# A change to a kernel

A Trainium2 kernel in raw Bass. Each change is traced through the code before it is run; then its result is given, and at the end why.

## The inputs

From the reference program:

~~~python
kernel_name = 'mk_flamingo_gated_d1_seqx_r4_f62d6f'
~~~

The reference program's inputs, by name, type and shape:

~~~text
x: float32 [16, 100, 512]
ctx_2048: float32 [16, 361, 512]
mask_BxS2_bf1: bool [16, 361]
g_xattn: float32 [1]
g_ffn: float32 [1]
L0_xattn_Wq: float32 [512, 512]
L0_xattn_Wk: float32 [512, 128]
L0_xattn_Wv: float32 [512, 128]
L0_xattn_Wo: float32 [512, 512]
L0_ffn_w_gate: float32 [2048, 512]
L0_ffn_w_up: float32 [2048, 512]
L0_ffn_w_down: float32 [512, 2048]
L0_ffn_ln_weight: float32 [2048]
~~~

## The kernel

This version passes the check below. Parts that the changes do not touch are left out, as marked.

~~~python
from contextlib import ExitStack
import concourse.bass as bass
from concourse import mybir
F32 = mybir.dt.float32
F32R = mybir.dt.float32r
BF16 = mybir.dt.bfloat16
U8 = mybir.dt.uint8
U16 = mybir.dt.uint16
ALU = mybir.AluOpType
ACT = mybir.ActivationFunctionType
AX_X = mybir.AxisListType.X
P = 128
B, SQ, D = 16, 100, 512
SK = 361
SKP = SK + 1
CT_BUFS = 3
G, HPG, DH = 4, 4, 32
H = G * HPG
HQ = HPG * SQ
C = D // P
CTW = C * SK + 1
F = 2048
FC = F // P
NJ = F // 512
T = B * SQ
NT, TAIL = T // P, T % P
KT = 121
KT_AT = [0, 120, 240]
KT_USED = [120, 120, 121]
UNITS = len(KT_AT) * G
PAIRS = H // 2
ROWS_S = 3 * DH + 5
ROWS = ROWS_S + 2
XG = 4
WCH = 3 * C
QCH = 1024
QN = WCH * F // QCH
MASKED = float(2 ** 100)
ROUND = float(1.5 * 2 ** 23)
MIDDLE = 2 ** 14
LN_EPS, Q_EPS, RMS_EPS = 1e-5, 1e-5, 1e-6
ABS_EARLY = 5
# ... lines 43 to 50 stand in the diff
O_TILES = (2, 3, 4, B)
BEHIND = {0: [("t", 2, 4)],
          1: [("t", 2, 5), ("turn", 1, 0), ("t", 2, 6)],
          2: [("t", 2, 7)],
          3: [("t", 2, 8), ("pv", 2, 0), ("t", 2, 9)],
          4: [],
          5: [("t", 2, 10), ("t", 2, 11), ("pv", 2, 1), ("t", 1, 0), ("t", 1, 1)],
          6: [],
          7: [("t", 1, 2), ("pv", 2, 2), ("t", 1, 3)]}
def flamingo_block(nc, x, ctx_t, mask, gates, wq, wk, wv, wo, w_ffn, ln_w, alibi_q, alibi_k, eye, out):
    base = (nc.sbuf_base + 31) // 32 * 32
    place = [base]
    def at(offset, name, shape, dt):
        return nc.alloc_sbuf_tensor_at(name, shape, dt, offset=offset)
    def size(shape, dt):
        n = 2 if dt == BF16 else 4
        for s in shape[1:]:
            n *= s
        return (n + 31) // 32 * 32
    def new(name, shape, dt):
        t = at(place[0], name, shape, dt)
        place[0] += size(shape, dt)
        return t
    def over(start, *specs):
        got = []
        for name, shape, dt in specs:
            got.append(at(start, name, shape, dt))
            start += size(shape, dt)
        return got, start
    ident = new("ident", [P, P], F32)
    small = new("small", [P, 224], F32)
    ones_keys = new("ones_keys", [P, DH], F32)
    ones_all = new("ones_all", [P, P], F32)
    r_w = place[0]
    w_q = new("w_q", [P, WCH, F], BF16)
    r_o = place[0]
    o_t = new("o_t", [P, HPG, T], F32)
    r_v = place[0]
    v_all = new("v_all", [KT, B, 3 * P], F32)
    r_c = place[0]
    ct = [new(f"ct{i}", [P, CTW], F32) for i in range(CT_BUFS)]
    cth0 = new("cth0", [P, CTW], F32R)
    ctl0 = new("ctl0", [P, CTW], F32R)
    wk_f = new("wk_f", [P, C, P], F32)
    wv_f = new("wv_f", [P, C, P], F32)
    wk_h = new("wk_h", [P, C, P], F32R)
    wk_l = new("wk_l", [P, C, P], F32R)
# ... lines 98 to 106 stand in the diff
    cth, ctl = [cth0, cth1], [ctl0, ctl1]
    end_a = place[0]
    (wq_f, wq_h, wq_l, xh1, abs_a0, abs_a1), e = over(
        r_w, ("wq_f", [P, C, D], F32), ("wq_h", [P, C, D], F32R), ("wq_l", [P, C, D], F32R),
        ("xh1", [P, C, HQ], F32R), ("abs_a0", [P, F], F32), ("abs_a1", [P, F], F32))
    assert e <= r_o
    (k_all,), e = over(r_w, ("k_all", [P, B, 2, SKP], F32R))
    assert e <= r_o
    qhl, e = over(r_o, *((f"qhl{i}", [P, XG, 2, HQ], F32R) for i in range(2)))
    assert e <= r_v
    abs_b = [over(r_o + i * size([P, XG, 2, HQ], F32R), (f"abs_b{i}", [P, F], F32))[0][0] for i in range(2)]
    abs_bufs = [abs_a0, abs_a1, *abs_b]
    (xl0, xl1, xt0), e = over(r_v, ("xl0", [P, C, HQ], F32R), ("xl1", [P, C, HQ], F32R), ("xt0", [SQ, XG, D], F32))
    assert e <= r_c
    (xh0, xt1), r_x = over(r_p, ("xh0", [P, C, HQ], F32R), ("xt1", [SQ, XG, D], F32))
    assert r_x <= end_a
    xh, xl = [xh0, xh1], [xl0, xl1]
    xt = [xt0, xt1]
    nm_q = new("nm_q", [SQ, 2 * H], F32R)
    nm_t = new("nm_t", [2 * H, SQ], F32R)
# ... lines 127 to 133 stand in the diff
    (mask_u, mask_r), e = over(e, ("mask_u", [B, SK], U8), ("mask_r", [B, SK], F32R))
# ... lines 135 to 150 stand in the diff
        ("ob0", [P, D], F32), ("ob1", [P, D], F32), ("sq_junk", [P, F // 2], F32),
        ("y_int", [P, F], BF16), ("lnw_halves", [P, F // 2], F32), ("yq_halves", [P, 8, P], BF16))
    assert e <= end_all
    xq = [xq0, xq1]
    xb, x1, silu_g, z, ob = [xb0, xb1], [x1_0, x1_1], [act0, act1], [z0, z1], [ob0, ob1]
    used = [0]
    def cols(n):
        used[0] += n
        assert used[0] <= small.shape[1]
        return small[:, used[0] - n:used[0]]
    gate_in, gate_t = cols(2), cols(2)
    minus_half, minus_round = cols(1), cols(1)
    round_mid, minus_mid = cols(1), cols(1)
    round_up = cols(1)
    bn6 = [cols(6 * XG) for _ in range(2)]
    mv = [cols(2 * XG) for _ in range(2)]
    var_eps = [cols(XG) for _ in range(2)]
    rstd = [cols(XG) for _ in range(2)]
    w_abs = cols(WCH)
    w_sum, w_mean, w_scale = cols(3), cols(3), cols(3)
    f_bn, f_mv, f_ve, f_rstd = cols(6), cols(2), cols(1), cols(1)
    f_am, f_amc, f_inv, f_s = cols(1), cols(1), cols(1), cols(1)
    f_cg, f_c, f_c2 = [cols(1), cols(1)], [cols(1), cols(1)], [cols(1), cols(1)]
    f_ssq, f_zmax = cols(2), cols(2)
    f_cc, f_var, f_r, f_f, f_zm, f_ym, f_yi = (cols(1) for _ in range(7))
    f_half = cols(2)
    f_qs, f_dq = [cols(1), cols(1)], [cols(1), cols(1)]
    w_g, w_u, w_dg = cols(1), cols(1), cols(1)
    q_scratch = nc.dram_tensor("q_scratch", [B, 2, P, HQ], F32, kind="Internal").ap()
    m_scratch = nc.dram_tensor("m_scratch", [B, SK], F32, kind="Internal").ap()
    x_rows = x.rearrange("b q d -> (b q) d")
    out_rows = out.rearrange("b q d -> (b q) d")
    ctx = ExitStack()
    with ctx:
        def psum(name, shape):
            return ctx.enter_context(nc.psum_tensor(name, shape, F32))
        def sem(name):
            return ctx.enter_context(nc.semaphore(name))
        bank = [psum(f"bank{i}", [P, 512]) for i in range(4)]
        wide = [psum(f"wide{i}", [P, 2, 512]) for i in range(2)]
        bank4 = [wide[0][:, 0, :], wide[0][:, 1, :], wide[1][:, 0, :], wide[1][:, 1, :]]
        pool_passed, dve_passed = sem("pool_passed"), sem("dve_passed")
        const_in = sem("const_in")
        wq_in, wkv_in = sem("wq_in"), sem("wkv_in")
        wo_in = sem("wo_in")
        consts_set = sem("consts_set")
# ... lines 197 to 203 stand in the diff
        wk_high, wk_low = sem("wk_high"), sem("wk_low")
        wo_high, wo_low = sem("wo_high"), sem("wo_low")
        x_in = [sem(f"x_in{i}") for i in range(2)]
        x_first = [sem(f"x_first{i}") for i in range(XG)]
        bn_done, mv_done, var_set, rstd_set = sem("bn_done"), sem("mv_done"), sem("var_set"), sem("rstd_set")
        xn_ready, xt_done = sem("xn_ready"), sem("xt_done")
        xh_ready, xl_ready = sem("xh_ready"), sem("xl_ready")
        q_done, qh_ready, ql_ready = sem("q_done"), sem("qh_ready"), sem("ql_ready")
        q_stored = [sem(f"q_stored{i}") for i in range(2)]
        abs_loaded = [sem(f"abs_loaded{i}") for i in range(4)]
        abs_done = sem("abs_done")
        wstat = sem("wstat")
        w_total = sem("w_total")
        w_scale_set = sem("w_scale_set")
        quant_loaded = [sem(f"quant_loaded{i}") for i in range(2)]
        quant_step, quant_done = sem("quant_step"), sem("quant_done")
        ct_in = [sem(f"ct_in{i}") for i in range(CT_BUFS)]
        cth_ready, ctl_ready = sem("cth_ready"), sem("ctl_ready")
        k_done, v_done, v_ready = sem("k_done"), sem("v_done"), sem("v_ready")
        kh_ready, kl_ready = sem("kh_ready"), sem("kl_ready")
        qk_in = [sem(f"qk_in{i}") for i in range(SLOTS)]
        s_done, s_maxed = sem("s_done"), sem("s_maxed")
        nm_split, nm_turned, nm_ready, nm_in = sem("nm_split"), sem("nm_turned"), sem("nm_ready"), sem("nm_in")
        st_done, exp_done = sem("st_done"), sem("exp_done")
        pv_done, o_ready = sem("pv_done"), sem("o_ready")
# ... lines 229 to 234 left out
        halves_whole, halves_turned = sem("halves_whole"), sem("halves_turned")
        xb_in = [sem(f"xb_in{i}") for i in range(2)]
        oh_ready, ol_ready, wo_done = sem("oh_ready"), sem("ol_ready"), sem("wo_done")
        x1_ready, ln_step, f_rstd_set = sem("x1_ready"), sem("ln_step"), sem("f_rstd_set")
        xd_ready, scale_step, scales_ready, c_ready = sem("xd_ready"), sem("scale_step"), sem("scales_ready"), sem("c_ready")
        ident_set = sem("ident_set")
        xq_rounded, first_turned, first_ready = sem("xq_rounded"), sem("first_turned"), sem("first_ready")
        x_whole, xq_turned = sem("x_whole"), sem("xq_turned")
        gu_done, silu_done, h_done = sem("gu_done"), sem("silu_done"), sem("h_done")
        sq_done, z_done, zmax_done = sem("sq_done"), sem("z_done"), sem("zmax_done")
        rms_step, rms_sum_set, rms_var_set, rms_set = sem("rms_step"), sem("rms_sum_set"), sem("rms_var_set"), sem("rms_set")
        qs_ready, dq_ready = sem("qs_ready"), sem("dq_ready")
        x1_kept = sem("x1_kept")
        y_rounded = sem("y_rounded")
        y_whole = [sem(f"y_whole{n}") for n in range(2)]
        y_turned = [sem(f"y_turned{n}") for n in range(2)]
        down_done, out_ready = sem("down_done"), sem("out_ready")
        out_stored = [sem(f"out_stored{i}") for i in range(2)]
        def pairs_loop(eng, first, count, step):
            with eng.Fori(0, count // 2) as i:
                for j in range(2):
                    step(i * 2 + (first + j), (first + j) % 2, i + (first + j) // 2)
        def abs_buffer(n):
            return n % 2 if n < ABS_EARLY else 2 + (n - ABS_EARLY) % 2
        def abs_count(n):
            return (n if n < ABS_EARLY else n - ABS_EARLY) // 2 + 1
# ... lines 261 to 267 stand in the diff
            pairs_loop(eng, 3, 6, step)
            for t, rows in ((9, (P, P, P)), (10, (P, P, TAIL)), (11, (P, P, 0))):
                step(t, t % 2, t // 2, *rows)
        block = ctx.enter_context(nc.Block())
        @block.sync
        def _(sp):
            def load_x(s):
                if s >= 2:
                    sp.wait_ge(xt_done, (s - 1) * C)
                sp.dma_start(xt[s % 2][:, :, :], x[s * XG:(s + 1) * XG].rearrange("b q d -> q b d")).then_inc(x_in[s % 2], 16)
            for k in range(XG):
                sp.dma_start(xt[0][:, k, :], x[k]).then_inc(x_first[k], 16)
            for dst, src in ((ident[:, :], eye), (gate_in, gates.rearrange("(a n) -> a n", a=1).broadcast_to([P, 2])),
                             (aq_f[96:101, :, :], alibi_q), (ak_f[96:103, :, :], alibi_k), (mask_u[:, :], mask)):
                sp.dma_start(dst, src).then_inc(const_in, 16)
            sp.dma_start(wq_f[:, :, :], wq).then_inc(wq_in, 16)
            load_x(1)
            for dst, src in ((wk_f, wk), (wv_f, wv)):
                for a in range(C):
                    sp.dma_start(dst[32 * a:32 * a + 32, :, :], src[:, a, :].rearrange("(i c) n -> i c n", c=C)).then_inc(wkv_in, 16)
            load_x(2)
            load_x(3)
            sp.wait_ge(mask_set, 1)
            sp.dma_start(m_scratch, mask_r[:, :].bitcast(F32)).then_inc(mask_stored, 16)
            def store_q(s):
                sp.wait_ge(qh_ready, (s + 1) * HPG)
                sp.wait_ge(ql_ready, (s + 1) * HPG)
                for k in range(XG):
                    sp.dma_start(q_scratch[s * XG + k].rearrange("t p n -> p t n"),
                                 qhl[s % 2][:, k, :, :].bitcast(F32)).then_inc(q_stored[s % 2], 16)
            def load_ct(b):
                if b >= CT_BUFS:
                    sp.wait_ge(v_done, b - CT_BUFS + 1)
                    sp.wait_ge(ctl_ready, b - CT_BUFS + 1)
                sp.dma_start(ct[b % CT_BUFS][:, 0:C * SK], ctx_t[b].rearrange("(p c) s -> p (c s)", p=P)).then_inc(ct_in[b % CT_BUFS], 16)
            for s in range(B // XG):
                store_q(s)
                if s == 0:
                    sp.wait_ge(pads_set, 1)
                if s < CT_BUFS:
                    load_ct(s)
            def store_max(b):
                sp.wait_ge(nm_ready, b + 1)
                for part in range(2):
                    sp.dma_start(qs[b % SLOTS][ROWS_S + part:ROWS_S + part + 1, :, :].bitcast(F32).rearrange("p g (h q) -> p (g h) q", h=HPG),
                                 nm_t[H * part:H * part + H, :].bitcast(F32)).then_inc(nm_in, 16)
            def load_qk(b):
                slot = b % SLOTS
                q, n = q_scratch[b:b + 1], "o t (d g) n -> (o t d) g n"
                for rows, src in ((qs[slot][0:2 * DH], q), (qs[slot][2 * DH:3 * DH], q[:, 0:1])):
                    sp.dma_start(rows.bitcast(F32), src.rearrange(n, g=G)).then_inc(qk_in[slot], 16)
# ... lines 319 to 327 stand in the diff
                if b + CT_BUFS < B:
                    load_ct(b + CT_BUFS)
                if b in QK_STEPS:
                    i = QK_STEPS[b]
                    if i == 0:
                        sp.wait_ge(mask_stored, 16)
                        sp.wait_ge(alibi_set, 6)
                        for k in range(2):
                            sp.wait_ge(q_stored[k], 16 * (B // 2))
# ... lines 337 to 350 stand in the diff
            def load_xb(t, par, rows=P):
                if not (isinstance(t, int) and t < 2):
                    sp.wait_ge(x1_ready, t - 1)
                for r in range(0, P, rows):
                    sp.dma_start(xb[par][r:r + rows, :], x_rows[bass.ds(t * P, rows)]).then_inc(xb_in[par], 16)
            for b in range(1, B + 1):
                attention_step(b)
                if b == 14:
                    sp.wait_ge(pv_done, 36)
                    load_xb(0, 0)
                    load_xb(1, 1)
            sp.wait_ge(quant_done, QN)
            sp.dma_start(lnw[:, :], ln_w.rearrange("(a n) -> a n", a=1).broadcast_to([P, F])).then_inc(lnw_in, 16)
            def store_out(t, par, rows=P):
                sp.wait_ge(out_ready, t + 1)
                sp.dma_start(out_rows[bass.ds(t * P, rows)], ob[par][0:rows, :]).then_inc(out_stored[par], 16)
            def turn_y(t, rows=P):
                if not (isinstance(t, int) and t == 0):
                    sp.wait_ge(down_done, t)
                for n in range(2):
                    sp.wait_ge(y_whole[n], t + 1)
                    sp.dma_start_transpose(yq[:, 8 * n:8 * n + 8, 0:rows],
                                           y_int[0:rows, F // 2 * n:F // 2 * (n + 1)]).then_inc(y_turned[n], 16)
            def turn_xq(t, rows=P):
                sp.wait_ge(x_whole, t)
                if t >= 2:
                    sp.wait_ge(gu_done, (t - 1) * NJ)
                sp.dma_start_transpose(xq[t % 2][:, :, 0:rows], x_int[0:rows, :]).then_inc(xq_turned, 16)
# ... lines 379 to 386 left out
                turn_xq(t + 1)
                if t + 3 <= NT:
                    load_xb(t + 3, (t + 3) % 2, P if t + 3 < NT else TAIL)
                if t == 1:
                    sp.wait_ge(pv_done, B * 3)
                    for i in range(2):
                        sp.dma_start(lnw_halves[64 * i:64 * i + 64, :],
                                     ln_w.rearrange("(a n) -> a n", a=2)[i:i + 1].broadcast_to([64, F // 2])).then_inc(halves_in, 16)
                store_out(t - 1, (t - 1) % 2)
                turn_y(t)
            turn_y_halves()
            store_out(NT - 1, 1)
            store_out(NT, 0, TAIL)
            sp.wait_ge(out_stored[0], 16 * 7)
            sp.wait_ge(out_stored[1], 16 * 6)
        @block.gpsimd
        def _(pool):
            def passed():
                pool.sem_inc(pool_passed, 1)
            def x_rstd(s, par, turn):
                pool.wait_ge(mv_done, (s + 1) * XG)
                passed()
                nc.gpsimd.tensor_scalar(var_eps[par][0:SQ, :], mv[par][0:SQ, 1:2 * XG:2], LN_EPS, None, ALU.add).then_inc(var_set, 1)
                pool.wait_ge(var_set, s + 1)
                nc.gpsimd.tensor_tensor(rstd[par][0:SQ, :], var_eps[par][0:SQ, :],
                                        minus_half[0:SQ, :].broadcast_to([SQ, XG]), ALU.pow).then_inc(rstd_set, 1)
# ... lines 413 to 423 stand in the diff
            def load_quant(n):
                nc.gpsimd.dma_start(quant_in[n % 2][:, :], w_ffn[n // 2, :, n % 2 * QCH:(n % 2 + 1) * QCH]).then_inc(quant_loaded[n % 2], 16)
            def quantise(n):
                buf = quant_in[n % 2][:, :]
                pool.wait_ge(quant_loaded[n % 2], (n // 2 + 1) * 16)
                nc.gpsimd.tensor_scalar(buf, buf, w_scale[:, n // 8:n // 8 + 1], ROUND, ALU.mult, ALU.add).then_inc(quant_step, 1)
                pool.wait_ge(quant_step, n * 2 + 1)
                nc.gpsimd.tensor_scalar(buf, buf, ROUND + 1.0, ROUND - 1.0, ALU.min, ALU.max).then_inc(quant_step, 1)
                pool.wait_ge(quant_step, n * 2 + 2)
                b = min((QUANT_BYTES * (n + 1) - 1) // STORED_K, B - 1)
                pool.wait_ge(qk_in[b % SLOTS], qk_count(b))
                nc.gpsimd.tensor_scalar(w_q[:, n // 2, n % 2 * QCH:(n % 2 + 1) * QCH], buf, -ROUND, 1.0, ALU.add, ALU.mult).then_inc(quant_done, 1)
                if n + 2 < QN:
                    pool.wait_ge(quant_done, n + 1)
# ... lines 438 to 444 stand in the diff
            def ln_rstd(t, rows=P):
                pool.wait_ge(ln_step, t * 2 + 2)
                passed()
                nc.gpsimd.tensor_scalar(f_ve[0:rows], f_mv[0:rows, 1:2], LN_EPS, None, ALU.add).then_inc(f_rstd_set, 1)
                pool.wait_ge(f_rstd_set, t * 2 + 1)
                nc.gpsimd.tensor_tensor(f_rstd[0:rows], f_ve[0:rows], minus_half[0:rows], ALU.pow).then_inc(f_rstd_set, 1)
            def o_low(t, rows=P):
                pool.wait_ge(oh_ready, t + 1)
                for r in range(0, P, rows):
                    op = nc.gpsimd.tensor_tensor(ol[:, :, r:r + rows], o_t[:, :, bass.ds(t * P, rows)], oh[:, :, r:r + rows].bitcast(F32),
                                                 ALU.subtract)
                op.then_inc(ol_ready, 1)
            def weigh(t, par, blocks, rows=P):
                for j in blocks:
                    if j == 0 and not (isinstance(t, int) and t < 2):
                        pool.wait_ge(y_whole[0], t - 1)
                        pool.wait_ge(y_whole[1], t - 1)
                    pool.wait_ge(h_done, t * NJ + (j + 1))
                    c = slice(512 * j, 512 * j + 512)
                    nc.gpsimd.tensor_tensor(z[par][0:rows, c], h[0:rows, c], lnw[0:rows, c], ALU.mult).then_inc(z_done, 1)
            def y_first(t, par, rows=P):
                pool.wait_ge(y_rounded, t * 2 + 1)
                if not (isinstance(t, int) and t == 0):
                    pool.wait_ge(y_turned[0], t * 16)
                passed()
                nc.gpsimd.tensor_scalar(y_int[0:rows, 0:F // 2], z[par][0:rows, 0:F // 2], -ROUND, 1.0, ALU.add, ALU.mult).then_inc(y_whole[0], 1)
# ... lines 471 to 476 left out
            def keep_x1(t, par, turn, rows=P):
                pool.wait_ge(x1_ready, t + 1)
                if not (isinstance(t, int) and t < 2):
# ... lines 480 to 482 left out
            def ffn_step(t, par, turn, rows=P, ahead=P, ahead2=P):
                second = isinstance(t, int) and t == 1
                if second:
                    weigh(t, par, (0,), rows)
                if not (isinstance(t, int) and t == 0):
                    y_first(t - 1, 1 - par)
                if ahead and not (isinstance(t, int) and t == 0):
# ... lines 490 to 510 left out
        def _(act):
            def copy_high(dst, src, scale=1.0):
                return nc.scalar.activation(dst, src, ACT.Identity, scale=scale)
            def x_high(s):
                for c in range(C):
                    act.wait_ge(xt_done, s * C + (c + 1))
                    if c == 0 and s > 1:
                        act.wait_ge(q_done, (s - 1) * HPG)
                    copy_high(xh[s % 2][:, c, :], bank[c][:, 0:HQ]).then_inc(xh_ready, 1)
# ... lines 520 to 531 left out
            def q_high(s, heads):
                for h in heads:
                    act.wait_ge(q_done, s * HPG + (h + 1))
                    if h == 0 and s > 1:
                        act.wait_ge(q_stored[s % 2], 16 * XG * (s // 2))
                    copy_high(qhl[s % 2][:, :, 0, h * SQ:(h + 1) * SQ], bank4[h][:, 0:HQ].rearrange("p (b q) -> p b q", b=XG),
# ... lines 538 to 567 left out
            def ctx_step(b):
# ... lines 569 to 575 left out
                copy_high(k_all[:, b, 0, :], bank[b % 2][:, 0:SKP]).then_inc(kh_ready, 1)
# ... lines 577 to 582 left out
            def exps(b, *units):
                for j in units:
                    act.wait_ge(st_done, b * UNITS + (j + 1))
                    if j % G == 0 and b > 0:
                        act.wait_ge(pv_done, b * 3 - (2 - j // G))
                    nc.scalar.activation(p_t[:, j, :], bank[j % 2][0:KT, 0:HQ], ACT.Exp).then_inc(exp_done, 1)
# ... lines 589 to 593 left out
            def keep_pv(b):
                act.wait_ge(pv_done, b * 3 + 3)
                nc.scalar.activation(o_t[:, :, b * SQ:(b + 1) * SQ], bank[2][:, 0:HQ].rearrange("p (h q) -> p h q", h=HPG),
                                     ACT.Identity).then_inc(o_copied, 1)
            def keep_sums(b):
                if b > 0:
                    act.wait_ge(newton_step, b * 2 - 1)
                nc.scalar.activation(sum_kept[:, :], bank[3][:, 0:HQ], ACT.Identity).then_inc(o_copied, 1)
            def log_sums(b):
                act.wait_ge(o_copied, b * 2 + 2)
                if not (isinstance(b, int) and b == 0):
                    act.wait_ge(o_ready, b)
                nc.scalar.activation(log_sum[:, :], sum_kept[:, :], ACT.Ln).then_inc(log_ready, 1)
            def inverse_sums(b):
                act.wait_ge(log_ready, b + 1)
                nc.scalar.activation(inv_sum[:, :], log_sum[:, :], ACT.Exp, scale=-1.0).then_inc(inv_ready, 1)
            def o_high(t, rows=P):
                if isinstance(t, int) and t < 4:
                    act.wait_ge(o_ready, O_TILES[t])
                if not (isinstance(t, int) and t == 0):
                    act.wait_ge(wo_done, t)
                for r in range(0, P, rows):
                    op = copy_high(oh[:, :, r:r + rows], o_t[:, :, bass.ds(t * P, rows)])
                op.then_inc(oh_ready, 1)
            def xq_round(t, rows=P):
                act.wait_ge(scales_ready, t + 1)
                if isinstance(t, int) and t == 1:
                    act.wait_ge(first_turned, 1)
                elif not (isinstance(t, int) and t == 0):
                    act.wait_ge(x_whole, t - 1)
                nc.scalar.activation(xq_f[0:rows, :], xd[0:rows, :], ACT.Identity,
                                     bias=(round_mid if isinstance(t, int) and t == 0 else round_up)[0:rows],
                                     scale=f_s[0:rows]).then_inc(xq_rounded, 1)
            def xq_whole(t, rows=P):
                act.wait_ge(xq_rounded, t + 1)
                if not (isinstance(t, int) and t == 1):
                    act.wait_ge(xq_turned, (t - 1) * 16)
                nc.scalar.activation(x_int[0:rows, :], xq_f[0:rows, :], ACT.Identity, bias=minus_round[0:rows]).then_inc(x_whole, 1)
# ... lines 632 to 666 left out
            for b in range(1, B + 1):
                attention_step(b)
                if b == 9:
                    act.wait_ge(wo_in, 64)
                    copy_high(wo_h[:, :, :], wo_f[:, :, :]).then_inc(wo_high, 1)
# ... lines 672 to 675 left out
            def silu(t, par, j, rows=P):
# ... lines 677 to 679 left out
                if not (isinstance(t, int) and t == 0 and j < 2):
# ... lines 681 to 683 left out
            def square(t, n, rows):
                act.wait_ge(h_done, t * NJ + 2 * (n + 1))
                if not (isinstance(t, int) and t == 0 and n == 0):
                    act.wait_ge(sq_done, t * 2 + n)
                if n == 0 and not (isinstance(t, int) and t == 0):
# ... lines 689 to 697 left out
            def y_second(t, par, rows=P):
                act.wait_ge(y_rounded, t * 2 + 2)
                if not (isinstance(t, int) and t == 0):
# ... lines 701 to 704 left out
            def ffn_step(t, par, turn, rows=P, ahead=P, ahead2=P):
                behind = not (isinstance(t, int) and t == 0)
                second = isinstance(t, int) and t == 1
# ... lines 708 to 749 left out
        def _(dve):
# ... lines 751 to 775 left out
            def x_low(s):
                for c in range(C):
                    dve.wait_ge(xh_ready, s * C + c + 1)
                    nc.vector.tensor_tensor(xl[s % 2][:, c, :], bank[c][:, 0:HQ], xh[s % 2][:, c, :].bitcast(F32), ALU.subtract).then_inc(xl_ready, 1)
            def q_low(s, heads):
                for h in heads:
                    dve.wait_ge(qh_ready, s * HPG + h + 1)
                    nc.vector.scalar_tensor_tensor(
                        out=qhl[s % 2][:, :, 1, h * SQ:(h + 1) * SQ], in0=bank4[h][:, 0:HQ].rearrange("p (b q) -> p b q", b=XG),
                        scalar=float(DH) ** -0.5, in1=qhl[s % 2][:, :, 0, h * SQ:(h + 1) * SQ].bitcast(F32),
                        op0=ALU.mult, op1=ALU.subtract).then_inc(ql_ready, 1)
            def constant_rows(i):
                dve.wait_ge(const_in, 80)
                nc.vector.tensor_copy(qs[i][96:101, :, :], aq_f[96:101, :, :]).then_inc(alibi_set, 1)
                nc.vector.tensor_copy(ks[i][96:103, :, :], ak_f[96:103, :, :]).then_inc(alibi_set, 1)
# ... lines 791 to 817 left out
            def ctx_step(b):
# ... lines 819 to 821 left out
                nc.vector.tensor_tensor(k_all[:, b, 1, :], bank[b % 2][:, 0:SKP], k_all[:, b, 0, :].bitcast(F32), ALU.subtract).then_inc(kl_ready, 1)
# ... lines 823 to 825 left out
            def weight_scales():
                dve.wait_ge(w_total, 1)
                nc.vector.tensor_scalar(w_mean, wide[1][:, 1, 400:403], 1.0 / (D * F), Q_EPS, ALU.mult, ALU.max).then_inc(wstat, 1)
# ... lines 829 to 845 left out
            def normalise(b, step):
                if step == 0:
                    dve.wait_ge(inv_ready, b + 1)
                    nc.vector.tensor_tensor(log_sum[:, :], sum_kept[:, :], inv_sum[:, :], ALU.mult).then_inc(newton_step, 1)
                elif step == 1:
                    dve.wait_ge(newton_step, b * 2 + 1)
                    nc.vector.scalar_tensor_tensor(out=log_sum[:, :], in0=log_sum[:, :], scalar=2.0, in1=inv_sum[:, :],
                                                   op0=ALU.subtract, op1=ALU.mult).then_inc(newton_step, 1)
                else:
                    dve.wait_ge(newton_step, b * 2 + 2)
                    o = o_t[:, :, bass.ds(b * SQ, SQ)]
                    nc.vector.scalar_tensor_tensor(out=o, in0=o, scalar=-1.0, in1=log_sum[:, :].rearrange("p (h q) -> p h q", h=HPG),
# ... lines 858 to 868 left out
            def normalise_last():
# ... lines 870 to 873 left out
                nc.vector.tensor_tensor(o, o, inv_sum[:, :].rearrange("p (h q) -> p h q", h=HPG), ALU.mult).then_inc(o_ready, 1)
# ... lines 875 to 877 left out
            for b in range(2, B):
# ... lines 879 to 884 left out
                if b == 10:
                    dve.wait_ge(wo_high, 1)
                    nc.vector.tensor_tensor(wo_l[:, :, :], wo_f[:, :, :], wo_h[:, :, :].bitcast(F32), ALU.subtract).then_inc(wo_low, 1)
            def residual(t, par, turn, rows=P):
                r = slice(0, rows)
                dve.wait_ge(wo_done, t + 1)
                dve.wait_ge(xb_in[par], turn * 16 + (32 if isinstance(t, int) and t == NT else 16))
                if not (isinstance(t, int) and t < 2):
                    dve.wait_ge(x1_kept, t - 1)
                product = wide[t][:, t, :] if isinstance(t, int) and t < 2 else bank[0][:, :]
# ... lines 895 to 902 left out
                nc.vector.bn_aggr(f_mv[0:rows], f_bn[0:rows]).then_inc(ln_step, 1)
            def center(t, par, rows=P):
                r = slice(0, rows)
                dve.wait_ge(ln_step, t * 2 + 2)
                if not (isinstance(t, int) and t == 0):
                    dve.wait_ge(xq_rounded, t)
                nc.vector.tensor_scalar(xd[r, :], x1[par][r, :], f_mv[r, 0:1], None, ALU.subtract).then_inc(xd_ready, 1)
            def xd_largest(t, rows=P):
                r = slice(0, rows)
                dve.wait_ge(xd_ready, t + 1)
                nc.vector.tensor_reduce(f_am[r], xd[r, :], AX_X, ALU.max, apply_absolute_value=True).then_inc(scale_step, 1)
            def xq_scales(t, par, rows=P):
                r = slice(0, rows)
                dve.wait_ge(f_rstd_set, t * 2 + 2)
                dve.wait_ge(scale_step, t * 3 + 1)
                nc.vector.tensor_scalar(f_amc[r], f_am[r], f_rstd[r], Q_EPS, ALU.mult, ALU.max).then_inc(scale_step, 1)
                dve.wait_ge(scale_step, t * 3 + 2)
                nc.vector.reciprocal(f_inv[r], f_amc[r]).then_inc(scale_step, 1)
                nc.vector.tensor_scalar(f_cg[par][r], f_amc[r], w_g[r], None, ALU.mult).then_inc(c_ready, 1)
                dve.wait_ge(scale_step, t * 3 + 3)
                nc.vector.tensor_scalar(f_s[r], f_inv[r], f_rstd[r], 127.0, ALU.mult, ALU.mult).then_inc(scales_ready, 1)
            def h_factors(t, par, rows=P):
                r = slice(0, rows)
                nc.vector.tensor_scalar(f_c[par][r], f_amc[r], w_u[r], None, ALU.mult).then_inc(c_ready, 1)
                dve.wait_ge(c_ready, t * 3 + 2)
                nc.vector.tensor_scalar(f_c2[par][r], f_c[par][r], f_c[par][r], 1.0 / F, ALU.mult, ALU.mult).then_inc(c_ready, 1)
# ... lines 929 to 935 stand in the diff
            def largest(t, par, n, rows=P):
                r = slice(0, rows)
                dve.wait_ge(z_done, t * NJ + 2 * (n + 1))
                nc.vector.tensor_reduce(f_zmax[r, n:n + 1], z[par][r, F // 2 * n:F // 2 * (n + 1)], AX_X, ALU.max,
                                        apply_absolute_value=True).then_inc(zmax_done, 1)
            def mean_square(t, par, rows=P):
                r = slice(0, rows)
                dve.wait_ge(sq_done, t * 2 + 2)
                dve.wait_ge(c_ready, t * 3 + 3)
                nc.vector.tensor_scalar(f_cc[r], f_ssq[r, 0:1], f_ssq[r, 1:2], f_c2[par][r], ALU.add, ALU.mult).then_inc(rms_sum_set, 1)
            def whole_largest(t, rows=P):
                r = slice(0, rows)
                dve.wait_ge(zmax_done, t * 2 + 2)
                nc.vector.tensor_reduce(f_zm[r], f_zmax[r], AX_X, ALU.max).then_inc(rms_step, 1)
            def h_scales(t, par, rows=P):
                r = slice(0, rows)
                n = t * 4
                dve.wait_ge(rms_set, t + 1)
                nc.vector.tensor_scalar(f_f[r], f_r[r], f_c[par][r], None, ALU.mult).then_inc(rms_step, 1)
                dve.wait_ge(rms_step, n + 2)
                nc.vector.tensor_scalar(f_ym[r], f_zm[r], f_f[r], Q_EPS, ALU.mult, ALU.max).then_inc(rms_step, 1)
                dve.wait_ge(rms_step, n + 3)
                nc.vector.reciprocal(f_yi[r], f_ym[r]).then_inc(rms_step, 1)
                nc.vector.tensor_scalar(f_dq[par][r], f_ym[r], w_dg[r], None, ALU.mult).then_inc(dq_ready, 1)
                dve.wait_ge(rms_step, n + 4)
                nc.vector.tensor_scalar(f_qs[par][r], f_yi[r], f_f[r], 127.0, ALU.mult, ALU.mult).then_inc(qs_ready, 1)
# ... lines 962 to 967 left out
            def ffn_step(t, par, turn, rows=P, ahead=P, ahead2=P):
                first = isinstance(t, int) and t == 0
                second = isinstance(t, int) and t == 1
# ... lines 971 to 973 left out
                if ahead and not first:
                    residual(t + 1, 1 - par, (t + 1) // 2 if isinstance(t, int) else turn + par, ahead)
# ... lines 976 to 996 left out
                if not (isinstance(t, int) and t == 0):
# ... lines 998 to 1000 left out
            nc.vector.tensor_copy(ident_b[:, :], ident[:, :]).then_inc(ident_set, 1)
# ... lines 1002 to 1053 left out
        def _(pe):
# ... lines 1055 to 1071 left out
            def project_q(s, heads):
# ... lines 1073 to 1075 left out
                for h in heads:
                    if s > 0:
                        pe.wait_ge(ql_ready, HPG * (s - 1) + h + 1)
                    cs = slice(h * P, (h + 1) * P)
                    three_pass(bank4[h][:, 0:HQ], [((wq_h[:, c, cs], wq_l[:, c, cs]), (xh[s % 2][:, c, :], xl[s % 2][:, c, :]))
# ... lines 1081 to 1088 left out
            def ctx_step(b):
# ... lines 1090 to 1099 left out
                if b >= 2:
                    pe.wait_ge(kl_ready, b - 1)
                three_pass(bank[b % 2][:, 0:SKP], [((wk_h[:, c, :], wk_l[:, c, :]),
                                                    (cth[b % 2][:, c * SK:c * SK + SKP], ctl[b % 2][:, c * SK:c * SK + SKP]))
# ... lines 1104 to 1108 left out
            def scores(b, u):
                if u == 0:
                    pe.wait_ge(qk_in[b % SLOTS], qk_count(b))
# ... lines 1112 to 1117 left out
                for k in range(2):
                    g, h = divmod(2 * u + k, HPG)
                    mm = nc.tensor.matmul(wide[u % 2][0:SQ, k, 0:SKP], qs[b % SLOTS][0:ROWS_S, g, h * SQ:(h + 1) * SQ],
                                          ks[b % SLOTS][0:ROWS_S, g, :], start=True, stop=True)
                mm.then_inc(s_done, 1)
            def scores_t(b, j):
                kt, g = divmod(j, G)
                if j == 0:
                    pe.wait_ge(nm_in, b * 32 + 32)
                    if b == 0:
                        pe.wait_ge(v_ready, B)
                        pe.wait_ge(kl_ready, B)
                if b > 0 or j > 1:
                    pe.wait_ge(exp_done, b * UNITS + (j - 1))
                nc.tensor.matmul(bank[j % 2][0:KT, 0:HQ], ks[b % SLOTS][:, g, KT_AT[kt]:KT_AT[kt] + KT], qs[b % SLOTS][:, g, :],
                                 start=True, stop=True).then_inc(st_done, 1)
            def values_and_sums(b, kt):
                n = KT_USED[kt]
                pe.wait_ge(exp_done, b * UNITS + G * (kt + 1))
# ... lines 1137 to 1140 left out
                for g in range(G):
                    nc.tensor.matmul(bank[2][32 * g:32 * g + 32, 0:HQ], v_all[0:n, b, kt * P + DH * g:kt * P + DH * (g + 1)],
                                     p_t[0:n, kt * G + g, :], start=(kt == 0), stop=(kt == 2), tile_position=(0, 32 * g))
                for g in range(G):
                    mm = nc.tensor.matmul(bank[3][32 * g:32 * g + 32, 0:HQ], ones_keys[0:n, :], p_t[0:n, kt * G + g, :],
# ... lines 1146 to 1152 left out
            def behind(b, u):
                for kind, old, n in BEHIND[u]:
# ... lines 1155 to 1158 left out
                    elif kind == "pv":
                        values_and_sums(b - old, n)
                    elif b > old:
# ... lines 1162 to 1164 left out
            for b in range(B):
# ... lines 1166 to 1168 left out
                if b in SCORES_AT:
                    new, first = SCORES_AT[b]
                    for u in range(first, first + 2):
                        scores(new, u)
# ... lines 1173 to 1180 left out
            def attention_out(t, rows=P):
                pe.wait_ge(ol_ready, t + 1)
                if isinstance(t, int) and t == 0:
                    pe.wait_ge(wo_low, 1)
                    pe.wait_ge(s_maxed, B * PAIRS)
                elif isinstance(t, int) and t == 1:
# ... lines 1187 to 1189 left out
                dst = wide[t][:, t, :] if isinstance(t, int) and t < 2 else bank[0][:, :]
                three_pass(dst[0:rows, :], [((oh[:, h, 0:rows], ol[:, h, 0:rows]), (wo_h[:, h, :], wo_l[:, h, :]))
                                                for h in range(HPG)]).then_inc(wo_done, 1)
            def first_turn_xq():
# ... lines 1194 to 1197 left out
                low = xq_f[:, :].bitcast(BF16)
                for c in range(C):
                    mm = nc.tensor.transpose(dst[:, c * P:(c + 1) * P], low[:, 2 * c * P:2 * (c + 1) * P:2], ident_b[:, :])
                mm.then_inc(first_turned, 1)
            def gate_up(t, par, blocks, rows=P):
                for j in blocks:
                    if j == 0 and isinstance(t, int) and t == 0:
                        pe.wait_ge(first_ready, 1)
                    elif j == 0:
                        pe.wait_ge(xq_turned, t * 16)
                    if not (isinstance(t, int) and t == 0 and j < 2):
# ... lines 1209 to 1214 left out
            def down(t, n, rows=P):
                if n == 0 and not (isinstance(t, int) and t == 0):
                    pe.wait_ge(out_ready, t)
                pe.wait_ge(y_turned[n], t * 16 + 16)
                for k in range(8 * n, 8 * n + 8):
                    mm = nc.tensor.matmul(bank[1][0:rows, :], yq[:, k, 0:rows], w_q[:, 2 * C + k // 4, (k % 4) * D:(k % 4 + 1) * D],
# ... lines 1221 to 1223 left out
            def ffn_step(t, par, turn, rows=P, ahead=P, ahead2=P):
                behind = not (isinstance(t, int) and t == 0)
                second = isinstance(t, int) and t == 1
# ... lines 1227 to 1276 left out
            def down_halves():
                pe.wait_ge(out_ready, NT)
                pe.wait_ge(halves_turned, 16)
                for k in range(8):
                    for i in range(2):
                        f = 8 * i + k
                        mm = nc.tensor.matmul(bank[1][0:TAIL, :], yq_halves[:, k, 64 * i:64 * i + 64],
                                              w_q[:, 2 * C + f // 4, (f % 4) * D:(f % 4 + 1) * D],
# ... lines 1285 to 1293 left out
def _constants():
# ... lines 1295 to 1301 left out
    keys = np.zeros((1, SKP), np.float32)
    keys[0, :SK] = np.arange(SK)
    one, none = np.ones_like(keys), np.zeros_like(keys)
    rows_k = np.repeat(np.stack([keys, keys, one, one, none, one, one]), G, 1)
    return rows_q.reshape(5, G, HQ), rows_k.reshape(7, G, SKP), np.eye(P, dtype=np.float32)
def kernel(x, ctx_2048, mask_BxS2_bf1, g_xattn, g_ffn, L0_xattn_Wq, L0_xattn_Wk, L0_xattn_Wv, L0_xattn_Wo,
# ... lines 1308 to 1314 left out
    wq = by_chunk(L0_xattn_Wq).reshape(P, C, G, HPG, DH).transpose(0, 1, 3, 4, 2).reshape(P, C, D)
    wo = np.asarray(L0_xattn_Wo).reshape(G, HPG, DH, D).transpose(0, 2, 1, 3).reshape(P, HPG, D)
    gate_up = [np.asarray(w).T.reshape(C, P, F) for w in (L0_ffn_w_gate, L0_ffn_w_up)]
    down = np.asarray(L0_ffn_w_down).T.reshape(C, C, P, D).transpose(0, 2, 1, 3).reshape(C, P, F)
    alibi_q, alibi_k, eye = _constants()
    given = {
# ... lines 1321 to 1324 left out
        "wq": wq, "wk": by_chunk(L0_xattn_Wk).reshape(P, C, G, DH).transpose(0, 1, 3, 2).reshape(P, C, P), "wv": by_chunk(L0_xattn_Wv), "wo": wo,
# ... lines 1326 to 1332 left out
    out = nc.dram_tensor("out", (B, SQ, D), F32, kind="ExternalOutput").ap()
# ... lines 1334 to 1336 left out
~~~

## The check

Each version is built for the chip and then run in the instruction-level simulator with its race detector on. The run must end, and the outputs must be finite and agree with the reference within bounds. A version can fail by a data race, a semaphore race, a deadlock, NaN or inf, wrong values, a read of memory that it has not written, or a refusal by the build. The simulator fills memory that was never written with NaN and refuses most reads of bytes that still belong to an earlier tile.

## Change 1, to the kernel above

~~~diff
--- before.py
+++ after.py
@@ -43,8 +43,8 @@
 ABS_AT = {2: 5, 4: 6, 6: 7, 8: 8, 10: 9, 12: 10, 14: 11}
 SCORES_AT = {8 + i: (i // 4, 2 * (i % 4)) for i in range(8)}
 QK_STEPS = {5: 0, 9: 1, 13: 2}
-SLOTS = 4
-LATE_SLOT = 3
+SLOTS = 5
+EARLY_SLOTS = 3
 STORED_K = 2 * SKP * 4
 QUANT_BYTES = QCH * 2
 NORMALISE_BEHIND = {3: (0, 1), 5: (2,)}
@@ -98,9 +98,10 @@
     r_i = place[0]
     quant_in = [new(f"quant_in{i}", [P, QCH], F32) for i in range(2)]
     r_a = place[0]
-    (qs_late, ks_late), r_wo = over(r_c, ("qs_late", [ROWS, G, HQ], F32R), ("ks_late", [ROWS, G, SKP], F32R))
-    qs = [qs_late if i == LATE_SLOT else new(f"qs{i}", [ROWS, G, HQ], F32R) for i in range(SLOTS)]
-    ks = [ks_late if i == LATE_SLOT else new(f"ks{i}", [ROWS, G, SKP], F32R) for i in range(SLOTS)]
+    (qs3, ks3, qs4, log_sum), r_wo = over(r_c, ("qs3", [ROWS, G, HQ], F32R), ("ks3", [ROWS, G, SKP], F32R),
+                                          ("qs4", [ROWS, G, HQ], F32R), ("log_sum", [P, HQ], F32))
+    qs = [new(f"qs{i}", [ROWS, G, HQ], F32R) for i in range(EARLY_SLOTS)] + [qs3, qs4]
+    ks = [new(f"ks{i}", [ROWS, G, SKP], F32R) for i in range(EARLY_SLOTS)] + [ks3]
     r_p = place[0]
     p_t = new("p_t", [KT, UNITS, HQ], F32)
     (cth1, ctl1), e = over(r_p, ("cth1", [P, CTW], F32R), ("ctl1", [P, CTW], F32R))
@@ -127,7 +128,7 @@
     row_max = [new(f"row_max{i}", [SQ, H], F32) for i in range(2)]
     inv_sum = new("inv_sum", [P, HQ], F32)
     sum_kept = new("sum_kept", [P, HQ], F32)
-    log_sum = new("log_sum", [P, HQ], F32)
+    ks.append(new("ks4", [ROWS, G, SKP], F32R))
     assert place[0] <= nc.sbuf_usable_end
     end_all = place[0]
     (aq_f,), e = over(r_x, ("aq_f", [ROWS, G, HQ], F32))
@@ -135,16 +136,15 @@
     assert e <= end_all
     (ak_f,), e = over(r_i, ("ak_f", [ROWS, G, SKP], F32))
     assert e <= r_a
-    (wo_f, wo_h, wo_l), e = over(
-        r_wo, ("wo_f", [P, HPG, D], F32), ("wo_h", [P, HPG, D], F32R), ("wo_l", [P, HPG, D], F32R))
+    (wo_l, wo_h), e = over(r_wo, ("wo_l", [P, HPG, D], F32R), ("wo_h", [P, HPG, D], F32R))
     assert e <= r_i
-    (oh, ol), e = over(r_wo, ("oh", [P, HPG, P], F32R), ("ol", [P, HPG, P], F32R))
+    (wo_f,), e = over(r_wo, ("wo_f", [P, HPG, D], F32))
     (lnw,), e = over(r_i, ("lnw", [P, F], F32))
     assert e <= r_a
-    (xb0, xb1, x1_0, x1_1, xd, xq_f, xq0, xq1, x_int, act0, act1, ident_b), e = over(
-        r_v, ("xb0", [P, D], F32), ("xb1", [P, D], F32), ("x1_0", [P, D], F32), ("x1_1", [P, D], F32),
-        ("xd", [P, D], F32), ("xq_f", [P, D], F32), ("xq0", [P, C, P], BF16), ("xq1", [P, C, P], BF16), ("x_int", [P, D], BF16), ("act0", [P, 512], F32),
-        ("act1", [P, 512], F32), ("ident_b", [P, P], BF16))
+    (oh, ol, xb0, xb1, x1_0, x1_1, xd, xq_f, xq0, ident_b, act0, act1, xq1, x_int), e = over(
+        r_v, ("oh", [P, HPG, P], F32R), ("ol", [P, HPG, P], F32R), ("xb0", [P, D], F32), ("xb1", [P, D], F32),
+        ("x1_0", [P, D], F32), ("x1_1", [P, D], F32), ("xd", [P, D], F32), ("xq_f", [P, D], F32), ("xq0", [P, C, P], BF16),
+        ("ident_b", [P, P], BF16), ("act0", [P, 512], F32), ("act1", [P, 512], F32), ("xq1", [P, C, P], BF16), ("x_int", [P, D], BF16))
     assert e <= r_c
     (h, z0, z1, yq, ob0, ob1, sq_junk, y_int, lnw_halves, yq_halves), e = over(
         r_a, ("h", [P, F], F32), ("z0", [P, F], F32), ("z1", [P, F], F32), ("yq", [P, FC, P], BF16),
@@ -197,7 +197,6 @@
         pads_set = sem("pads_set")
         gate_done = sem("gate_done")
         alibi_set = sem("alibi_set")
-        late_set = sem("late_set")
         mask_set = sem("mask_set")
         mask_stored = sem("mask_stored")
         wq_high, wq_low = sem("wq_high"), sem("wq_low")
@@ -261,7 +260,7 @@
         def turned_at(b):
             return wide[1][0:2 * H, 0, 400:400 + SQ] if b == 0 else bank[2][0:2 * H, 400:400 + SQ]
         def qk_count(b):
-            return 96 * (b // SLOTS + 1)
+            return 96 * (b // SLOTS + 1) + (48 if b % SLOTS >= EARLY_SLOTS else 0)
         def ffn_steps(eng, step):
             for t in range(3):
                 step(t, t % 2, t // 2)
@@ -319,9 +318,10 @@
                 for third, part in enumerate((0, 0, 1)):
                     sp.dma_start(ks[slot][DH * third:DH * (third + 1)].bitcast(F32),
                                  k_all[:, b, part, :].bitcast(F32)).then_inc(qk_in[slot], 16)
-                if b == LATE_SLOT:
-                    store_max(1)
-                    sp.wait_ge(late_set, 2)
+                if EARLY_SLOTS <= b < SLOTS:
+                    for rows, src in ((qs[slot][96:101, :, :], qs[0][96:101, :, :]), (ks[slot][96:100, :, :], ks[0][96:100, :, :]),
+                                      (ks[slot][101:103, :, :], ks[0][101:103, :, :])):
+                        sp.dma_start(rows.bitcast(F32), src.bitcast(F32)).then_inc(qk_in[slot], 16)
                 sp.dma_start(ks[slot][100:101, :, 0:SK].bitcast(F32),
                              m_scratch[b:b + 1].rearrange("(o g) n -> o g n", g=1).broadcast_to([1, G, SK])).then_inc(qk_in[slot], 16)
             for b in range(B):
@@ -337,14 +337,12 @@
                     sp.wait_ge(kl_ready, i + 1)
                     load_qk(i)
             def attention_step(b):
+                store_max(b - 1)
                 if b == 1:
-                    store_max(0)
                     sp.wait_ge(kl_ready, B)
-                    load_qk(LATE_SLOT)
-                elif b > 2:
-                    store_max(b - 1)
-                if 2 <= b < B - 2:
-                    sp.wait_ge(st_done, (b - 1) * UNITS)
+                if b >= 3:
+                    sp.wait_ge(st_done, (b - 2) * UNITS)
+                if b < B - 2:
                     load_qk(b + 2)
                 if 5 <= b <= 8:
                     sp.dma_start(wo_f[:, b - 5, :], wo[:, b - 5, :]).then_inc(wo_in, 16)
@@ -413,11 +411,6 @@
             pool.wait_ge(consts_set, 1)
             for s in range(B // XG):
                 x_rstd(s, s % 2, s // 2)
-            def late_rows():
-                pool.wait_ge(kl_ready, B)
-                nc.gpsimd.tensor_copy(qs_late[96:101, :, :], qs[0][96:101, :, :]).then_inc(late_set, 1)
-                nc.gpsimd.tensor_copy(ks_late[96:103, :, :], ks[0][96:103, :, :]).then_inc(late_set, 1)
-                pool.wait_ge(late_set, 2)
             pool.wait_ge(rstd_set, B // XG)
             pool.wait_ge(alibi_set, 6)
             pool.wait_ge(v_done, B - 2)
@@ -438,7 +431,6 @@
                     load_quant(n + 2)
             load_quant(0)
             load_quant(1)
-            late_rows()
             pool.wait_ge(w_scale_set, 1)
             for n in range(QN):
                 quantise(n)
@@ -929,7 +921,9 @@
             def by_up(t, j, rows=P):
                 r = slice(0, rows)
                 dve.wait_ge(silu_done, t * NJ + (j + 1))
-                if j == 0 and not (isinstance(t, int) and t == 0):
+                if j == 0 and isinstance(t, int) and t == 0:
+                    dve.wait_ge(st_done, B * UNITS)
+                elif j == 0:
                     dve.wait_ge(z_done, t * NJ)
                     dve.wait_ge(sq_done, t * 2)
                 nc.vector.tensor_tensor(h[r, 512 * j:512 * j + 512], silu_g[j % 2][r, :], wide[j % 2][r, 1, :], ALU.mult).then_inc(h_done, 1)
~~~

### Trace

**Step 1: hunks in order.**
- Constants: `SLOTS` goes 4→5, and `EARLY_SLOTS = 3` replaces `LATE_SLOT`.
- Layout: `qs3`, `ks3`, `qs4` and `log_sum` lie at `r_c`, which moves `r_wo`.
- `ks4` replaces `log_sum` at the end of SBUF.
- `wo_l`/`wo_h` start at `r_wo`, with `wo_f` over `wo_l`. `oh`/`ol` move to `r_v`, whose list is reordered.
- `late_set` goes.
- `qk_count` adds 48 for slots 3 and 4.
- `load_qk` fills the constant rows of slots 3 and 4 by three DMAs.
- `attention_step`: `store_max(b - 1)` always runs, loads run two ahead, and the `st_done` wait changes.
- `late_rows` on Pool goes.
- `by_up(0, 0)` waits `st_done` 192.

**Step 2: space.** Is there room for `ks4`? In bytes per partition:
- constants 512+896+128+512 = 2048
- `w_q` 49152, `o_t` 25600, `v_all` 24576
- `r_c` block 5·5792+4·2048 = 37152
- `quant_in` 8192
- three early slots 3·(6400+5792) = 36576
- `p_t` 19200
- `nm_q` 128, `nm_t` 416, `row_max` 128
- `inv_sum` and `sum_kept` 3200, `ks4` 5792

The total is 212160. The Trainium skill's SBUF page gives about 208 KiB usable, 212992, so 832 bytes stay for the base. The base value is not printed; with a small base `assert place[0] <= nc.sbuf_usable_end` holds.

**Step 3: overlays.** At `r_c`, 6400+5792+6400+1600 = 20192, and two `wo` tiles of 8192 end at 36576 ≤ 37152. `wo_f` and `wo_l` share exact addresses. The subtraction `wo_f - wo_h` into `wo_l` is elementwise at the same address, and `wo_h` was made before it (`wo_high`). The `r_v` list ends at 23808 ≤ 24576. This closes.

**Step 4: early bytes under the new tiles.** Could `load_qk(3)` overwrite live `ct`? It follows `sp.wait_ge(kl_ready, B)`, so the K matmuls of all batches have ended, and they need the split `ct`. `qs4` and `log_sum` reach into `cth0`, last used by batch 14. PE completes matmuls in order, and K of batch 15 is issued after that step. `log_sum` is first written behind `o_copied`, later still. `ks4` overlaps `mask_r` (22464..23936 from `r_p`, against 23072 onward), but `mask_stored` is awaited at `i == 0`. No conflict here.

**Step 5: slot rotation.** Batches 0, 1 and 2 load by `QK_STEPS`. Step b=1 loads 3, b=2 loads 4, b=3 loads 5 into slot 0 after `st_done` 12, meaning batch 0 is finished. At b=8, batch 10 takes slot 0 after `st_done` 72, so batches 0..5 are done. At b=13, batch 15 takes slot 0 after 132, so batches 0..10 are done, and batch 10 was that slot's owner. The rotation is ordered.

**Step 6: counts.** A normal load is two q, three k and one mask DMA: 6·16 = 96. A first load in slot 3 or 4 adds three DMAs, 48. `qk_count(3)` = 144 and `qk_count(8)` = 240. Each wait is for the full sum, so no partial count suffices. `store_max(b - 1)` for b=1..16 gives 32 per batch, matching `nm_in` at `b * 32 + 32`. The Pool wait in `quantise` uses the same function. The count is right.

**Step 7: the tail.** Slot 0 now holds batch 15, and `h` lies over `qs0`. `dve.wait_ge(st_done, B * UNITS)` is 192, all of `scores_t`, so `h` cannot race it. `z` and `yq` follow `h`. Could the wait deadlock? It would if PE put a `gate_up` waiting on `h_done` ahead of the last `scores_t`; PE's order there is left out, so this stays open.

**Step 8: constant rows of slots 3 and 4.** Before, `late_rows` copied `ks[0][96:103, :, :]` into `ks_late`: all seven rows, all 362 columns. Row 100 then had its mask columns written over by the DMA into `ks[slot][100:101, :, 0:SK]`, columns 0..360. Who writes `[100, g, 361]` now?

The new DMAs are `ks[slot][96:100, :, :]` and `ks[slot][101:103, :, :]`. Row 100 is skipped, and the mask DMA stops at column 360. The `k_all` copies cover rows 0..95 only. `constant_rows(i)` would write 96..102, but `alibi_set, 6` counts two per slot, so three slots, the early ones.

So four elements of row 100, one per group, have no writer under the names `ks3` and `ks4`.

**Step 9: are they read?** `scores` takes `ks[b % SLOTS][0:ROWS_S, g, :]`. `ROWS_S` = 3·32+5 = 101, so rows 0..100, with all 362 columns into `wide[u % 2][0:SQ, k, 0:SKP]`. Element `[100, g, 361]` is read by every scores matmul of batches 3, 4, 8, 9, 13 and 14. `scores_t` reaches 240+121 = 361 exclusive, so it does not touch it.

**Step 10: what the bytes hold.** In `ks3`, byte 6400+1444 of `r_c` lies in `ct1`, so partition 100 holds old context data. In `ks4`, group 0's element is at 23072+1444 = 24516 from `r_p`. `aq_f` ends at 20992 and `mask_r` at 23936 (and covers 16 partitions only); the FFN overlay from `r_a` ends near 10528. No printed tile ever covers these bytes at partition 100. They are unwritten, hence NaN, when batch 4's scores read them. A memset in the left-out start code could change this only if it named `ks4`; `pads_set` gates `load_ct`, which points at the `ct` pad column instead.

**Step 11: effect.** The contraction makes score column 361 depend on that element: stale for batch 3, NaN for batch 4. Whether the row maximum takes column 361 is in left-out lines; the matmul read itself occurs on every schedule.

**Step 12: weighing.** The certain finding is the hole at row 100, column 361 of the two late `ks` slots, read by `scores`. The tail deadlock and the SBUF margin are only possible. The forecast is a refused read of memory never written or still holding an earlier tile's data; NaN on the way is the nearest alternative.

Verdict before the run: it reads memory that it has not written, or goes out of bounds (chance of passing: 14 in 100).

### Result

The version read memory that it had not written, or went out of bounds.

~~~text
RuntimeError: Attempt to read data for sbuf tensor ks3_68 (id: 25) accessed memory that's potentially conflicting with
  - ct1_57 (line 64, 
~~~

## Trying a fix

Steps 8 to 10 found this fault. The message names `ks3` over `ct1`: elements `[100, g, 361]` for g = 0 to 2 start at `r_c` bytes 7844, 9292 and 10740, inside `ct1`. Its second part is cut. Both late slots need row 100's pad, ordered before the mask.

~~~diff
--- before.py
+++ after.py
@@ -261,5 +261,5 @@
             return wide[1][0:2 * H, 0, 400:400 + SQ] if b == 0 else bank[2][0:2 * H, 400:400 + SQ]
         def qk_count(b):
-            return 96 * (b // SLOTS + 1) + (48 if b % SLOTS >= EARLY_SLOTS else 0)
+            return 96 * (b // SLOTS + 1) + (32 if b % SLOTS >= EARLY_SLOTS else 0)
         def ffn_steps(eng, step):
             for t in range(3):
@@ -320,7 +320,7 @@
                                  k_all[:, b, part, :].bitcast(F32)).then_inc(qk_in[slot], 16)
                 if EARLY_SLOTS <= b < SLOTS:
-                    for rows, src in ((qs[slot][96:101, :, :], qs[0][96:101, :, :]), (ks[slot][96:100, :, :], ks[0][96:100, :, :]),
-                                      (ks[slot][101:103, :, :], ks[0][101:103, :, :])):
+                    for rows, src in ((qs[slot][96:101, :, :], qs[0][96:101, :, :]), (ks[slot][96:103, :, :], ks[0][96:103, :, :])):
                         sp.dma_start(rows.bitcast(F32), src.bitcast(F32)).then_inc(qk_in[slot], 16)
+                    sp.wait_ge(qk_in[slot], 112)
                 sp.dma_start(ks[slot][100:101, :, 0:SK].bitcast(F32),
                              m_scratch[b:b + 1].rearrange("(o g) n -> o g n", g=1).broadcast_to([1, G, SK])).then_inc(qk_in[slot], 16)
~~~

The copy now brings column 361 of row 100. Seven DMAs precede the new wait, so 112 is their full sum; the mask DMA makes 128, as `qk_count` now says. The wait also ends the read of `ks[0]` row 100 before batch 5 overwrites it. No space is added. The main risk is what the first fault hid: the `st_done` 192 wait in `by_up`, whose order against PE's left-out lines cannot be checked. Chance of passing: 73 in 100.

The patched version passed the check.

The run passed and confirms the count of 128 and the wait for 112; the patched version was not run on a chip. The patch cures the fault: row 100 is copied whole before the mask DMA writes part of it. The wait also covers the five q and k DMAs of the same load, more than that order needs. The try's sentence that the pad must be ordered before the mask holds only for a copy that spans the whole row: column 361 and the mask's columns 0 to 360 are different bytes, so a write of column 361 alone would need no such order.

## Why change 1 failed

The deciding rule is the checker's, as the message shows: most reads of bytes that still belong to an earlier tile are refused, this matmul's read among them. Before the change `late_rows` on Pool protected these lines by copying `ks[0][96:103, :, :]`, row 100 whole; `_constants` puts the `none` row there, so column 361 was zero.

On a chip the matmul would take stale context data into score column 361. Whether the row maximum uses that column is in lines left out, so harm is unclear.

The trace in hindsight. Step 8 decided it, by asking who writes `[100, g, 361]`; steps 9 and 10 gave the read and the place. The recounts hold: 212160 bytes, 36576 and 23808 for the overlays, `qk_count(8)` 240 in the failing version, and `st_done` 72 at b=8.

The read of unwritten bytes for batch 4 in `ks4` (steps 10 and 11) was not reached, since the refusal on `ks3` ended the run.

Step 2's base, step 7's PE order and step 11's row maximum rested on values or lines not printed. The failing run got past the space assertion. The patched version keeps the `st_done` wait of 192 and finishes, so step 7's deadlock does not occur there.

To carry over. When a whole-row copy into a tile is split into row ranges, list each row and pad column the later matmul reads and name its writer; here a mask DMA of `SK` columns did not cover a row of `SKP`.
